# A change to a kernel

A Trainium2 kernel in raw Bass. Each change is traced through the code before it is run; then its result is given, and at the end why.

## The inputs

From the reference program:

~~~python
kernel_name = 'mk_conv_seq_d1_conv_nhwc768_1b4fcf'
_drawn_inputs = setup_inputs
def setup_inputs(seed: int = 0):
    np.random.seed(seed)
    _w = jnp.asarray
    def _rec_inputs():
        import jax
        import jax.numpy as jnp
        _gk = jax.random.key(seed)
        x = -4.65e-05 + 0.9999 * jax.random.normal(jax.random.fold_in(_gk, 1), (4, 128, 128, 768), jnp.float32)
        return x
    x = _rec_inputs()
    def _L0_conv_setup():
        import jax, jax.numpy as jnp
        import numpy as np
        HIDDEN = 768
        NUM_BLOCKS = 8
        BLOCK = HIDDEN // NUM_BLOCKS
        FACTOR = 1
        LAMBDA = 0.01
        SCALE = 0.02
        def _softshrink(v, lam):
            return jnp.sign(v) * jnp.maximum(jnp.abs(v) - lam, 0.0)
        key = jax.random.key(seed)
        k0, k1, k2, k3, k4 = jax.random.split(key, 5)
        B, H, W, C = (4, 128, 128, HIDDEN)
        x = jax.random.normal(k0, (B, H, W, C), dtype=jnp.float32)
        w1 = SCALE * jax.random.normal(k1, (2, NUM_BLOCKS, BLOCK, BLOCK * FACTOR), dtype=jnp.float32)
        b1 = SCALE * jax.random.normal(k2, (2, NUM_BLOCKS, BLOCK * FACTOR), dtype=jnp.float32)
        w2 = SCALE * jax.random.normal(k3, (2, NUM_BLOCKS, BLOCK * FACTOR, BLOCK), dtype=jnp.float32)
        b2 = SCALE * jax.random.normal(k4, (2, NUM_BLOCKS, BLOCK), dtype=jnp.float32)
        return {'x': x, 'w1': w1, 'b1': b1, 'w2': w2, 'b2': b2}
    _L0_conv_all = _L0_conv_setup()
    _L0_conv_in = {k: v for k, v in _L0_conv_all.items() if k in ('w1', 'b1', 'w2', 'b2', )}
    del _L0_conv_all
    return {
        "x": x,
        "L0_conv_w1": _L0_conv_in["w1"],
        "L0_conv_b1": _L0_conv_in["b1"],
        "L0_conv_w2": _L0_conv_in["w2"],
        "L0_conv_b2": _L0_conv_in["b2"],
    }
def setup_inputs(seed=0):
    import zlib
    import numpy as np
    out = dict(_drawn_inputs(seed))
    spreads = {}
    factors = {'L0_conv_b1': 8.0}
    for name, (base, spread) in spreads.items():
        noise = np.random.default_rng([zlib.crc32(name.encode()), seed]).standard_normal(out[name].shape)
        drawn = base * np.exp(spread * noise) if base else spread * noise
        out[name] = jnp.asarray(drawn.astype(out[name].dtype))
    for name, factor in factors.items():
        out[name] = (out[name] * factor).astype(out[name].dtype)
    return out
~~~

## The kernel

This version passes the check below.

~~~python
from contextlib import ExitStack
import numpy as np
import concourse.bass as bass
from concourse import mybir
F32 = mybir.dt.float32
F32R = mybir.dt.float32r
ALU = mybir.AluOpType
ACT = mybir.ActivationFunctionType
IMAGES, SIZE, HIDDEN, BLOCKS = 4, 128, 768, 8
BLOCK = HIDDEN // BLOCKS
UNITS = IMAGES * BLOCKS
HALF = SIZE // 2
LAMBDA = 0.01
FW_EVEN, FW_ODD, FH, IH, FLIP_RE, FLIP_IM, IW_COS, IW_SIN = (slice(SIZE * i, SIZE * (i + 1)) for i in range(8))
GROUPS = [(1, 2, 3, 4), (0, None, HALF, None)] + [tuple(range(k, k + 4)) for k in range(5, HALF - 3, 4)]
GROUPS += [(HALF - 3, HALF - 2, HALF - 1, None)]
NS = len(GROUPS)
REAL = 1
PITCH = SIZE + 4
A_SLOTS = 4
NA = SIZE // A_SLOTS
CHUNK = 4
NQ = BLOCK // CHUNK
RING = 3
LAG = RING - 1
F_SLOTS = [(0, HALF + 1), (HALF + 1, SIZE)]
FQ = len(F_SLOTS)
NF = NQ * FQ
PIECES = [(1, 16), (17, 32), (33, 48), (49, HALF - 1)]
ROWS = [[(0, 17), (112, 128)], [(17, 33), (96, 112)], [(33, 49), (80, 96)], [(49, 80)]]
NP = len(PIECES)
FOLD_ROWS = 8
NFOLD = 2 * NP
NROWS = sum(map(len, ROWS))
A_ORDER = [g for i in range(NA // 2) for g in (i, NA - 1 - i)]
SEGMENTS = [(0, 0, BLOCK, 0, 0), (0, BLOCK, SIZE, 1, 0), (1, 0, HALF, 1, SIZE - BLOCK), (1, HALF, SIZE, 0, 0),
            (2, 0, BLOCK - HALF, 0, HALF), (2, BLOCK - HALF, SIZE, 1, 0)]
W2_COLUMNS = [tile * 2 * BLOCK for tile, *_ in SEGMENTS]
NEGATED = [(BLOCK, SIZE, 0), (0, HALF, 2 * BLOCK), (BLOCK - HALF, HALF, 4 * BLOCK), (HALF, SIZE, 4 * BLOCK)]
def constants():
    k = np.arange(SIZE)
    cos = np.cos(2 * np.pi * np.outer(k, k) / SIZE)
    sin = np.sin(2 * np.pi * np.outer(k, k) / SIZE)
    kw = np.arange(1, HALF)
    even, odd = np.zeros((SIZE, SIZE)), np.zeros((SIZE, SIZE))
    even[:, 0], even[:, 1] = cos[:, 0], cos[:, HALF]
    odd[:, -2], odd[:, -1] = cos[:, 0], cos[:, HALF]
    for w in kw:
        re = 4 * ((w - 1) // 2) + (w - 1) % 2
        im = re + (2 if w < HALF - 1 else 1)
        even[:, 2 + re], even[:, 2 + im] = cos[:, w], -sin[:, w]
        odd[:, re], odd[:, im] = sin[:, w], cos[:, w]
    fh = np.concatenate([cos[:HALF + 1], sin[HALF + 1:]])
    fh[[0, HALF]] /= 2
    ih = np.concatenate([cos[:, :HALF + 1], -sin[:, HALF + 1:]], axis=1)
    iw_cos, iw_sin = np.zeros((SIZE, SIZE)), np.zeros((SIZE, SIZE))
    iw_cos[-2], iw_cos[-1] = cos[0], cos[HALF]
    iw_sin[-2], iw_sin[-1] = -cos[0], -cos[HALF]
    iw_cos[0:-2:2], iw_cos[1:-2:2] = 2 * cos[kw], -2 * sin[kw]
    iw_sin[0:-2:2], iw_sin[1:-2:2] = -2 * sin[kw], -2 * cos[kw]
    flip = np.eye(SIZE)[(-k) % SIZE]
    scale = 1.0 / SIZE
    parts = [even * scale, odd * scale, fh, ih, (np.eye(SIZE) + flip) / 2, (np.eye(SIZE) - flip) / 2,
             iw_cos * scale, iw_sin * scale]
    return np.concatenate(parts, axis=1).astype(np.float32)
def fourier_mlp(nc, x, w1, b1, w2, b2, dft, out):
    with ExitStack() as ctx:
        def sb(name, shape, dtype=F32):
            return ctx.enter_context(nc.sbuf_tensor(name, shape, dtype))
        def sem(name):
            return ctx.enter_context(nc.semaphore(name))
        xs = [sb(f"x{i}", [SIZE, SIZE, BLOCK]) for i in range(2)]
        spectrum = sb("spectrum", [SIZE, SIZE * PITCH])
        U = spectrum[:, :].rearrange("p (s j) -> p s j", j=PITCH)
        whole = [sb(f"whole{i}", [SIZE, 2, SIZE, 2]) for i in range(2)]
        halved = [sb(f"halved{i}", [SIZE, SIZE, 2]) for i in range(2)]
        mixed = [sb(f"mixed{i}", [SIZE, 2, 2, 2 * BLOCK]) for i in range(2)]
        hidden = sb("hidden", [SIZE, 2, 2, SIZE])
        middle = sb("middle", [SIZE, 2, SIZE])
        excess = sb("excess", [SIZE, BLOCK, 8])
        real_kw = sb("real_kw", [SIZE, BLOCK, 6])
        sums_high, sums_low = (sb(f"sums_{x}", [SIZE, RING, SIZE, CHUNK], F32R) for x in ("high", "low"))
        doubled = sb("doubled", [SIZE, FOLD_ROWS, BLOCK])
        mats = sb("mats", [SIZE, 6 * SIZE])
        iw_high, iw_low = (sb(f"iw_{x}", [SIZE, 2, SIZE], F32R) for x in ("high", "low"))
        w1_whole = [sb(f"w1_whole{i}", [SIZE, 2, BLOCK]) for i in range(2)]
        w1_halved = [sb(f"w1_halved{i}", [SIZE, 2, BLOCK]) for i in range(2)]
        w2t = [sb(f"w2t{i}", [SIZE, 6 * BLOCK]) for i in range(2)]
        over = sb("over", [SIZE, 1])
        b1t = [sb(f"b1t{i}", [SIZE, 3]) for i in range(2)]
        LOW_ROW = 32
        b2t = [sb(f"b2t{i}", [LOW_ROW + 1, 2 * BLOCK]) for i in range(2)]
        b2_high = sb("b2_high", [LOW_ROW + 1, 2 * BLOCK], F32R)
        b2_parts = sb("b2_parts", [SIZE, 2 * BLOCK], F32R)
        picks = sb("picks", [SIZE, SIZE], F32R)
        b2_rows = [sb(f"b2_rows{i}", [SIZE, 2, BLOCK]) for i in range(2)]
        psum = ctx.enter_context(nc.psum_tensor("psum", [SIZE, 8, 512], F32))
        def bank(i, p=SIZE, n=512):
            return psum[0:p, i, 0:n]
        E_BANKS, F_BANKS = 3, [0, 1, 7]
        F_LAST = {NF - 3: 4, NF - 2: 5, NF - 1: 0}
        AHEAD = 2
        def bank_a(at):
            return bank(2 + at if at < AHEAD else 4 + at % 4, BLOCK)
        def bank_b(k):
            return bank(k // 2)[:, (k % 2) * 2 * BLOCK:(k % 2 + 1) * 2 * BLOCK]
        both_b = psum[:, 0:2, 0:4 * BLOCK].rearrange("p y (i o) -> p i y o", i=2)
        bank_c = bank(2).rearrange("p (y i h) -> p y i h", y=2, i=2)
        middle_c = bank(3, SIZE, 2 * SIZE).rearrange("p (i h) -> p i h", i=2)
        def bank_d(s):
            pair = psum[:, 4 + 2 * (s % 2):6 + 2 * (s % 2), :].rearrange("p y n -> p (y n)")
            return pair.rearrange("p (q n) -> p q n", q=8)[:, :, 0:BLOCK]
        def rows_d(s):
            return 8 if None not in GROUPS[s] else 6
        def parts_d(s):
            return bank_d(s).rearrange("p q c -> p c q")[:, :, 0:rows_d(s)]
        bank_flip = bank(0, SIZE, 2 * BLOCK).rearrange("p (k c) -> p k c", k=2)
        def bank_e(q):
            return bank(4 + q % E_BANKS).rearrange("p (c h) -> p h c", h=SIZE)
        def bank_f(q, j):
            lo, hi = F_SLOTS[j]
            k = q * FQ + j
            return bank(F_LAST.get(k, F_BANKS[k % len(F_BANKS)]), SIZE, (hi - lo) * CHUNK).rearrange("p (h c) -> p h c", c=CHUNK)
        x_loaded = [[sem(f"x_loaded{i}_{p}") for p in range(NP)] for i in range(2)]
        x_folded = [sem(f"x_folded{i}") for i in range(2)]
        x_stored = [sem(f"x_stored{i}") for i in range(2)]
        w_loaded = [sem(f"w_loaded{i}") for i in range(2)]
        W_LOADS = 7 + 3 * len(SEGMENTS) + 3
        W_SIGNS = 2 + len(NEGATED)
        mats_loaded, iw_loaded = sem("mats_loaded"), sem("iw_loaded")
        iw_split = sem("iw_split")
        padding_set = sem("padding_set")
        w_negated = sem("w_negated")
        middle_done = sem("middle_done")
        u_zeroed = sem("u_zeroed")
        whole_gathered, halved_gathered = sem("whole_gathered"), sem("halved_gathered")
        a_done, a_copied = sem("a_done"), sem("a_copied")
        b_done, b_copied = sem("b_done"), sem("b_copied")
        c_done, relu_done = sem("c_done"), sem("relu_done")
        d_done, excess_done, shrunk = sem("d_done"), sem("excess_done"), sem("shrunk")
        b2_split, seeded = sem("b2_split"), sem("seeded")
        flip_done, flip_copied = sem("flip_done"), sem("flip_copied")
        e_done, high_copied, low_copied = sem("e_done"), sem("high_copied"), sem("low_copied")
        f_done, f_added = sem("f_done"), sem("f_added")
        pool_steps, dve_sums = sem("pool_steps"), sem("dve_sums")
        unfold_even, unfolded = sem("unfold_even"), sem("unfolded")
        block = ctx.enter_context(nc.Block())
        PAIRS = UNITS // 2
        PER_IMAGE = BLOCKS // 2
        def channels(m, par):
            return bass.ds((m % PER_IMAGE) * (2 * BLOCK) + par * BLOCK, BLOCK)
        def pixels(t, m, par):
            return t[m // PER_IMAGE].rearrange("h w c -> w h c")[:, :, channels(m, par)]
        def mirrored(t, lo, hi):
            return t[:, SIZE - hi:SIZE - lo + 1, :][:, ::-1, :]
        def columns(s):
            return [k for k, kw in enumerate(GROUPS[s]) if kw is not None]
        def pairs(s):
            return 1 if GROUPS[s][1] is None else 2
        @block.sync
        def _(sp):
            def load_x(m, par):
                src = pixels(x, m, par)
                for p, rows in enumerate(ROWS):
                    for lo, hi in rows:
                        sp.dma_start(xs[par][:, lo:hi, :], src[:, lo:hi, :]).then_inc(x_loaded[par][p], 16)
            def load_w(m, par):
                blk = (m % PER_IMAGE) * 2 + par
                def put(dst, src):
                    sp.dma_start(dst, src).then_inc(w_loaded[par], 16)
                put(w1_whole[par][0:BLOCK], w1[:, blk].rearrange("r i o -> i r o"))
                for t, lo, rows in ((w1_whole, BLOCK, slice(HALF, BLOCK)), (w1_halved, 0, slice(0, HALF)),
                                    (w1_halved, HALF, slice(0, HALF))):
                    for half in range(2):
                        put(t[par][lo:lo + rows.stop - rows.start, half], w1[half ^ 1, blk, rows])
                for (tile, lo, hi, r, c), col in zip(SEGMENTS, W2_COLUMNS):
                    rows = slice(c, c + hi - lo)
                    for half in range(2):
                        put(w2t[par][lo:hi, col + half * BLOCK:col + (half + 1) * BLOCK], w2[half ^ r, blk, rows])
                    with nc.allow_non_contiguous_dma(reason="a bias on each partition"):
                        put(b1t[par][lo:hi, tile:tile + 1], b1[r, blk, rows].unsqueeze(1))
                put(b2_rows[par][:, :, :], b2[:, blk].partition_broadcast(SIZE))
                for row in (0, LOW_ROW):
                    put(b2t[par][row:row + 1, :].rearrange("p (r c) -> p r c", r=2), b2[:, blk].unsqueeze(0))
            def store(m, par):
                dst = pixels(out, m, par)
                for i, rows in enumerate(ROWS):
                    sp.wait_ge(unfolded, (m * 2 + par) * NP + (i + 1))
                    for lo, hi in rows:
                        sp.dma_start(dst[:, lo:hi, :], xs[par][:, lo:hi, :]).then_inc(x_stored[par], 16)
            sp.dma_start(mats[:, :], dft[:, 0:6 * SIZE]).then_inc(mats_loaded, 16)
            sp.dma_start(excess[:, :, :].rearrange("p a b -> p (a b)")[:, 0:2 * SIZE],
                         dft[:, 6 * SIZE:]).then_inc(iw_loaded, 16)
            load_x(0, 0)
            load_w(0, 0)
            load_x(0, 1)
            load_w(0, 1)
            with sp.Fori(0, PAIRS - 1) as m:
                for par in range(2):
                    store(m, par)
                    sp.wait_ge(x_stored[par], (m + 1) * (16 * NROWS))
                    load_x(m + 1, par)
                    load_w(m + 1, par)
            for par in range(2):
                store(PAIRS - 1, par)
            for par in range(2):
                sp.wait_ge(x_stored[par], PAIRS * 16 * NROWS)
        @block.gpsimd
        def _(pool):
            def fold(m, par):
                t = xs[par]
                steps = (m * 2 + par - 1) * (2 * NFOLD)
                for i in range(NFOLD):
                    lo, hi = i * FOLD_ROWS + 1, min((i + 1) * FOLD_ROWS, HALF - 1)
                    if i % 2 == 0:
                        pool.wait_ge(x_loaded[par][i // 2], (m + 1) * (16 * len(ROWS[i // 2])))
                    up, down, twice = t[:, lo:hi + 1, :], mirrored(t, lo, hi), doubled[:, 0:hi + 1 - lo]
                    if i > 0:
                        pool.wait_ge(x_folded[par], m * NFOLD + i)
                    pool.tensor_tensor(twice, down, down, ALU.add).then_inc(pool_steps, 1)
                    pool.tensor_tensor(up, up, down, ALU.add).then_inc(pool_steps, 1)
                    ends = t[:, 0:1] if i == 0 else t[:, HALF:HALF + 1]
                    if i in (0, NFOLD - 1):
                        pool.tensor_tensor(ends, ends, ends, ALU.add)
                    pool.wait_ge(pool_steps, steps + 2 * (i + 1))
                    pool.tensor_tensor(down, up, twice, ALU.subtract).then_inc(x_folded[par], 1)
            fold(0, 1)
            with pool.Fori(1, PAIRS) as m:
                for par in range(2):
                    pool.wait_ge(x_folded[1 - par], (m + par) * NFOLD)
                    fold(m, par)
        @block.scalar
        def _(act):
            def gather(s):
                w, h, first = whole[s % 2], halved[s % 2], GROUPS[s][0]
                if s == REAL:
                    re, im = (U[:, :, j:j + 2].rearrange("p s k -> p k s") for j in (2, SIZE + 2))
                    act.activation(w[0:BLOCK, :, :, 0], re[0:BLOCK], ACT.Copy)
                    act.activation(w[BLOCK:SIZE, :, :, 0], im[HALF:BLOCK], ACT.Copy).then_inc(whole_gathered, 1)
                    act.activation(h[0:HALF, :, 0], im[0:HALF, 0], ACT.Copy)
                    act.activation(h[HALF:SIZE, :, 0], im[0:HALF, 1], ACT.Copy).then_inc(halved_gathered, 1)
                    return
                j = 2 + 2 * first
                if GROUPS[s][3] is None:
                    act.activation(w[0:BLOCK, 0], U[0:BLOCK, :, j:j + 2], ACT.Copy)
                    act.activation(w[BLOCK:SIZE, 0], U[HALF:BLOCK, :, j + 2:j + 4], ACT.Copy)
                    act.activation(w[0:BLOCK, 1, :, 0], U[0:BLOCK, :, j + 4], ACT.Copy)
                    act.activation(w[BLOCK:SIZE, 1, :, 0], U[HALF:BLOCK, :, j + 5], ACT.Copy).then_inc(whole_gathered, 1)
                    act.activation(h[0:HALF], U[0:HALF, :, j + 2:j + 4], ACT.Copy)
                    act.activation(h[HALF:SIZE, :, 0], U[0:HALF, :, j + 5], ACT.Copy).then_inc(halved_gathered, 1)
                    return
                parts = U[:, :, j:j + 8].rearrange("p s (y c r) -> p c y s r", y=2, c=2)
                act.activation(w[0:BLOCK], parts[0:BLOCK, 0], ACT.Copy)
                act.activation(w[BLOCK:SIZE], parts[HALF:BLOCK, 1], ACT.Copy).then_inc(whole_gathered, 1)
                act.activation(h[0:HALF], parts[0:HALF, 1, 0], ACT.Copy)
                act.activation(h[HALF:SIZE], parts[0:HALF, 1, 1], ACT.Copy).then_inc(halved_gathered, 1)
            with act.Fori(0, PAIRS) as m:
                for par in range(2):
                    n = m * 2 + par
                    for i, g in enumerate(A_ORDER):
                        act.wait_ge(a_done, n * NA + (i + 1))
                        src = bank_a(i).rearrange("p (s j) -> p s j", s=A_SLOTS)
                        lo = g * A_SLOTS
                        if lo < HALF:
                            last = act.activation(U[0:BLOCK, lo:lo + A_SLOTS, 2:SIZE + 2], src, ACT.Copy)
                        elif lo == HALF:
                            act.activation(U[0:BLOCK, lo:lo + 1, 2:SIZE + 2], src[:, 0:1], ACT.Copy)
                            last = act.activation(U[0:BLOCK, lo + 1:lo + A_SLOTS, 4:SIZE + 4], src[:, 1:], ACT.Copy)
                        else:
                            last = act.activation(U[0:BLOCK, lo:lo + A_SLOTS, 4:SIZE + 4], src, ACT.Copy)
                        last.then_inc(a_copied, 1)
                    act.wait_ge(u_zeroed, n + 2)
                    act.wait_ge(a_copied, n * NA + NA)
                    gather(0)
                    act.wait_ge(w_loaded[par], (m + 1) * W_LOADS * 16)
                    for s in range(NS + 2):
                        if s + 1 < NS:
                            if s >= 1:
                                act.wait_ge(b_done, n * NS + s)
                            gather(s + 1)
                        if s >= 2:
                            t = s - 2
                            act.wait_ge(d_done, n * NS + (t + 1))
                            if t >= 1:
                                act.wait_ge(shrunk, n * NS + t)
                            act.activation(excess[:, :, 0:rows_d(t)], parts_d(t), ACT.Relu,
                                           bias=over[:, 0:1]).then_inc(excess_done, 1)
                        if 1 <= s <= NS:
                            t = s - 1
                            act.wait_ge(c_done, n * NS + (t + 1))
                            act.activation(hidden[:, 0, 0:pairs(t)], bank_c[:, 0, 0:pairs(t)], ACT.Relu, bias=b1t[par][:, 0:1])
                            k = pairs(t) if None not in GROUPS[t] else 1
                            act.activation(hidden[:, 1, 0:k], bank_c[:, 1, 0:k], ACT.Relu,
                                           bias=b1t[par][:, 2:3]).then_inc(relu_done, 1)
                    act.wait_ge(flip_done, n + 1)
                    act.activation(U[:, 0:BLOCK, SIZE + 2:].rearrange("p c k -> p k c"), bank_flip,
                                   ACT.Copy).then_inc(flip_copied, 1)
                    for q in range(NQ):
                        act.wait_ge(e_done, n * NQ + (q + 1))
                        act.activation(sums_high[:, q % RING], bank_e(q), ACT.Copy).then_inc(high_copied, 1)
        @block.vector
        def _(dve):
            dve.memset(over[:, :], -LAMBDA).then_inc(padding_set, 1)
            dve.memset(b2_parts[:, :].bitcast(F32), 0.0).then_inc(padding_set, 1)
            dve.memset(picks[:, :].bitcast(F32), 0.0).then_inc(padding_set, 1)
            dve.wait_ge(padding_set, 3)
            for row in (0, LOW_ROW):
                dve.memset(picks[row:row + 1, :].bitcast(F32), 1.0).then_inc(padding_set, 1)
            iw = excess[:, :, :].rearrange("p a b -> p (a b)")[:, 0:2 * SIZE].rearrange("p (a b) -> p a b", a=2)
            dve.wait_ge(iw_loaded, 16)
            dve.tensor_copy(iw_high[:, :, :], iw).then_inc(iw_split, 1)
            dve.wait_ge(iw_split, 1)
            dve.tensor_tensor(iw_low[:, :, :], iw, iw_high[:, :, :], ALU.subtract).then_inc(iw_split, 1)
            t = xs[0]
            for i, (lo, hi) in enumerate(PIECES):
                up, down = t[:, lo:hi + 1, :], mirrored(t, lo, hi)
                dve.wait_ge(x_loaded[0][i], 16 * len(ROWS[i]))
                dve.tensor_tensor(up, up, down, ALU.add).then_inc(dve_sums, 1)
                ends = t[:, 0:1] if i == 0 else t[:, HALF:HALF + 1]
                if i in (0, NP - 1):
                    dve.tensor_tensor(ends, ends, ends, ALU.add)
                dve.wait_ge(dve_sums, i + 1)
                dve.scalar_tensor_tensor(down, down, -2.0, up, op0=ALU.mult, op1=ALU.add).then_inc(x_folded[0], 2)
            dve.memset(U[0:BLOCK, HALF + 1:SIZE, 2:4], 0.0).then_inc(u_zeroed, 1)
            with dve.Fori(0, PAIRS) as m:
                for par in range(2):
                    n = m * 2 + par
                    x_unit = xs[par]
                    dve.memset(U[0:BLOCK, 0:HALF + 1, SIZE + 2:SIZE + 4], 0.0).then_inc(u_zeroed, 1)
                    dve.wait_ge(w_loaded[par], (m + 1) * W_LOADS * 16)
                    for part in (w1_whole[par][BLOCK:SIZE, 0], w1_halved[par][:, 0]):
                        dve.tensor_scalar(part, part, -1.0, None, ALU.mult).then_inc(w_negated, 1)
                    for lo, hi, col in NEGATED:
                        part = w2t[par][lo:hi, col:col + BLOCK]
                        dve.tensor_scalar(part, part, -1.0, None, ALU.mult).then_inc(w_negated, 1)
                    dve.tensor_copy(b2_parts[0:1, :], b2t[par][0:1, :]).then_inc(b2_split, 1)
                    dve.tensor_copy(b2_high[LOW_ROW:, :], b2t[par][LOW_ROW:, :]).then_inc(b2_split, 1)
                    dve.wait_ge(b2_split, n * 3 + 2)
                    dve.tensor_tensor(b2_parts[LOW_ROW:LOW_ROW + 1, :], b2t[par][LOW_ROW:, :], b2_high[LOW_ROW:, :],
                                      ALU.subtract).then_inc(b2_split, 1)
                    for s in range(NS + 2):
                        if s < NS:
                            k = pairs(s)
                            dve.wait_ge(b_done, n * NS + (s + 1))
                            dve.tensor_copy(mixed[s % 2][:, 0:k], both_b[:, 0:k]).then_inc(b_copied, 1)
                        if s >= 2:
                            t, rows = s - 2, rows_d(s - 2)
                            dve.wait_ge(excess_done, n * NS + (t + 1))
                            j = 2 + 2 * GROUPS[t][0]
                            dst = real_kw[:, :, :] if t == REAL else U[:, 0:BLOCK, j:j + rows]
                            dve.scalar_tensor_tensor(dst, parts_d(t), LAMBDA, excess[:, :, 0:rows], op0=ALU.add,
                                                     op1=ALU.min).then_inc(shrunk, 1)
                        if 1 <= s <= NS:
                            t = s - 1
                            dve.wait_ge(c_done, n * NS + (t + 1))
                            dve.tensor_scalar(middle[:, 0:pairs(t)], middle_c[:, 0:pairs(t)], b1t[par][:, 1:2], 0.0,
                                              ALU.add, ALU.max).then_inc(middle_done, 1)
                        if 2 <= s < NS:
                            k = rows_d(s) // 2
                            dve.wait_ge(shrunk, n * NS + (s - 1))
                            dve.tensor_copy(bank_d(s).rearrange("p (k r) c -> p k r c", r=2)[:, 0:k],
                                            b2_rows[par][:, :, :].unsqueeze(1).broadcast_to([SIZE, k, 2, BLOCK])).then_inc(seeded, 1)
                    for q in range(NQ + LAG):
                        if q < NQ:
                            dve.wait_ge(high_copied, n * NQ + (q + 1))
                            dve.tensor_tensor(sums_low[:, q % RING], bank_e(q), sums_high[:, q % RING],
                                              ALU.subtract).then_inc(low_copied, 1)
                        if q >= LAG:
                            c = (q - LAG) * CHUNK
                            for j, (lo, hi) in enumerate(F_SLOTS):
                                dve.wait_ge(f_done, n * NF + ((q - LAG) * FQ + (j + 1)))
                                part = x_unit[:, lo:hi, c:c + CHUNK]
                                dve.scalar_tensor_tensor(part, part, 0.5, bank_f(q - LAG, j), op0=ALU.mult,
                                                         op1=ALU.add).then_inc(f_added, 1)
                    dve.wait_ge(f_added, n * NF + NF)
                    for i in range(NP + 1):
                        if i < NP:
                            lo, hi = PIECES[i]
                            dve.tensor_tensor(x_unit[:, lo:hi + 1, :], x_unit[:, lo:hi + 1, :], mirrored(x_unit, lo, hi),
                                              ALU.add).then_inc(unfold_even, 1)
                        if i > 0:
                            lo, hi = PIECES[i - 1]
                            dve.wait_ge(unfold_even, n * NP + i)
                            dve.scalar_tensor_tensor(mirrored(x_unit, lo, hi), mirrored(x_unit, lo, hi), -2.0,
                                                     x_unit[:, lo:hi + 1, :], op0=ALU.mult,
                                                     op1=ALU.add).then_inc(unfolded, 1)
        @block.tensor
        def _(pe):
            def mat(columns):
                return mats[:, columns]
            def stage_a(m, par, n, first, end):
                for at, g in list(enumerate(A_ORDER))[first:end]:
                    if at % (NA // NP) == 0:
                        pe.wait_ge(x_folded[par], m * NFOLD + 2 * (at // (NA // NP) + 1))
                    if at >= AHEAD + 4:
                        pe.wait_ge(a_copied, n * NA + (at - 3))
                    if at == 3:
                        pe.wait_ge(f_added, n * NF)
                    for i in range(A_SLOTS):
                        slot = g * A_SLOTS + i
                        last = pe.matmul(bank_a(at)[:, i * SIZE:(i + 1) * SIZE], xs[par][:, slot, :],
                                         mat(FW_EVEN if slot <= HALF else FW_ODD), start=True, stop=True)
                    last.then_inc(a_done, 1)
            def stage_b_whole(par, n, s):
                if s == 0:
                    pe.wait_ge(w_negated, (n + 1) * W_SIGNS)
                    pe.wait_ge(f_added, n * NF)
                else:
                    pe.wait_ge(b_copied, n * NS + s)
                pe.wait_ge(whole_gathered, n * NS + (s + 1))
                for k in columns(s):
                    pe.matmul(bank_b(k), whole[s % 2][:, k // 2, :, k % 2], w1_whole[par][:, :, :].rearrange("p r o -> p (r o)"),
                              start=k % 2 == 0, stop=False, skip_group_check=True)
            def stage_b_halved(par, n, s):
                pe.wait_ge(halved_gathered, n * NS + (s + 1))
                for i in range(2):
                    for y in range(2):
                        if i + 2 * y in columns(s):
                            rows = slice(y * HALF, (y + 1) * HALF)
                            last = pe.matmul(bank_b(i + 2 * y), halved[s % 2][rows, :, i],
                                             w1_halved[par][rows, :, :].rearrange("p r o -> p (r o)"),
                                             start=False, stop=True, skip_group_check=True)
                last.then_inc(b_done, 1)
            def stage_c(n, s):
                pe.wait_ge(b_copied, n * NS + (s + 1))
                if s >= 1:
                    pe.wait_ge(relu_done, n * NS + s)
                    pe.wait_ge(middle_done, n * NS + s)
                for i in range(pairs(s)):
                    flat = mixed[s % 2][:, i].rearrange("p y o -> p (y o)")
                    out = [bank_c[:, 0, i], middle_c[:, i], bank_c[:, 1, i]]
                    for tile in range(3 if i + 2 in columns(s) else 2):
                        last = pe.matmul(out[tile], flat[:, tile * SIZE:(tile + 1) * SIZE], mat(FH), start=True, stop=True)
                last.then_inc(c_done, 1)
            def sums_d(s, k):
                return bank_d(s)[:, 2 * k:2 * k + 2]
            def w2_tile(par, rows, tile):
                return w2t[par][rows, tile * 2 * BLOCK:(tile + 1) * 2 * BLOCK].rearrange("p (r c) -> p r c", r=2)
            def stage_d_outer(par, n, s):
                if s == 0:
                    pe.wait_ge(b2_split, n * 3 + 3)
                pe.wait_ge(relu_done, n * NS + (s + 1))
                if s >= 2:
                    pe.wait_ge(seeded, n * (NS - 2) + (s - 1))
                else:
                    bias = b2_parts[:, :].rearrange("p (r c) -> p r c", r=2).unsqueeze(1).broadcast_to([SIZE, 2, 2, BLOCK])
                    for y in range(2):
                        pe.matmul(bank_d(s)[:, 4 * y:4 * y + 4].rearrange("p (k r) c -> p k r c", r=2), picks[:, :], bias,
                                  start=True, stop=False, skip_group_check=True)
                for k in columns(s):
                    pe.matmul(sums_d(s, k), hidden[:, k // 2, k % 2], w2_tile(par, slice(0, SIZE), 2 * (k // 2)),
                              start=False, stop=False, skip_group_check=True)
            def stage_d_middle(par, n, s):
                pe.wait_ge(middle_done, n * NS + (s + 1))
                for i in range(2):
                    for y in range(2):
                        if i + 2 * y in columns(s):
                            rows = slice(y * HALF, (y + 1) * HALF)
                            last = pe.matmul(sums_d(s, i + 2 * y), middle[rows, i], w2_tile(par, rows, 1),
                                             start=False, stop=True, skip_group_check=True)
                last.then_inc(d_done, 1)
            def flip(n):
                pe.wait_ge(shrunk, n * NS + (REAL + 1))
                pe.matmul(bank_flip, mat(FLIP_RE), real_kw[:, :, 0::4].rearrange("p c k -> p k c"), start=True, stop=False)
                pe.matmul(bank_flip, mat(FLIP_IM), real_kw[:, :, 1::4].rearrange("p c k -> p k c"), start=False, stop=True).then_inc(flip_done, 1)
            def stage_e(n, q):
                if q == 0:
                    pe.wait_ge(shrunk, n * NS + NS)
                    pe.wait_ge(flip_copied, n + 1)
                for i in range(CHUNK):
                    last = pe.matmul(bank_e(q)[:, :, i], U[:, q * CHUNK + i, 4:], mat(IH), start=True, stop=True)
                last.then_inc(e_done, 1)
            def stage_f(n, q):
                pe.wait_ge(low_copied, n * NQ + (q + 1))
                for j, (lo, hi) in enumerate(F_SLOTS):
                    k = q * FQ + j
                    if k == NF - 1:
                        pe.wait_ge(f_added, n * NF + (NF - 5))
                    elif k >= len(F_BANKS) and k not in F_LAST:
                        pe.wait_ge(f_added, n * NF + (k - len(F_BANKS) + 1))
                    high, low = sums_high[:, q % RING, lo:hi], sums_low[:, q % RING, lo:hi]
                    pe.matmul(bank_f(q, j), iw_high[:, j], high, start=True, stop=False)
                    pe.matmul(bank_f(q, j), iw_high[:, j], low, start=False, stop=False)
                    pe.matmul(bank_f(q, j), iw_low[:, j], high, start=False, stop=True).then_inc(f_done, 1)
            pe.wait_ge(iw_split, 2)
            pe.wait_ge(mats_loaded, 16)
            pe.wait_ge(padding_set, 5)
            with pe.Fori(0, PAIRS) as m:
                for par in range(2):
                    n = m * 2 + par
                    stage_a(m, par, n, AHEAD * par, NA)
                    for s in range(NS + 2):
                        if s < NS:
                            stage_b_whole(par, n, s)
                        if s >= 2:
                            stage_d_outer(par, n, s - 2)
                            stage_d_middle(par, n, s - 2)
                        if s < NS:
                            stage_b_halved(par, n, s)
                        if 1 <= s <= NS:
                            stage_c(n, s - 1)
                        if s == NS:
                            flip(n)
                    if par == 0:
                        stage_a(m, 1, n + 1, 0, AHEAD)
                    for q in range(NQ + LAG):
                        if q < NQ:
                            stage_e(n, q)
                        if q >= LAG:
                            stage_f(n, q - LAG)
INPUTS = ["x", "L0_conv_w1", "L0_conv_b1", "L0_conv_w2", "L0_conv_b2"]
def kernel(**inputs):
    import concourse.bacc as bacc
    from concourse.bass_utils import run_bass_kernel_spmd
    nc = bacc.Bacc("TRN2", target_bir_lowering=False, num_devices=1, dynamic_dma_scratch_size=1024)
    arrays = {name: np.ascontiguousarray(inputs[name]) for name in INPUTS}
    arrays["dft"] = constants()
    args = [nc.dram_tensor(name, a.shape, F32, kind="ExternalInput").ap() for name, a in arrays.items()]
    out = nc.dram_tensor("out", arrays["x"].shape, F32, kind="ExternalOutput").ap()
    fourier_mlp(nc, *args, out)
    result = run_bass_kernel_spmd(nc, [arrays], core_ids=[0])
    return result.results[0]["out"]
~~~

## The check

Each version is built for the chip and then run in the instruction-level simulator with its race detector on. The run must end, and the outputs must be finite and agree with the reference within bounds. A version can fail by a data race, a semaphore race, a deadlock, NaN or inf, wrong values, a read of memory that it has not written, or a refusal by the build. The simulator fills memory that was never written with NaN and refuses most reads of bytes that still belong to an earlier tile.

## Change 1, to the kernel above

~~~diff
--- before.py
+++ after.py
@@ -33,6 +33,8 @@
 NFOLD = 2 * NP
 NROWS = sum(map(len, ROWS))
 A_ORDER = [g for i in range(NA // 2) for g in (i, NA - 1 - i)]
+EARLY = 24
+INNER = (EARLY // 2 * A_SLOTS, SIZE - EARLY // 2 * A_SLOTS)
 SEGMENTS = [(0, 0, BLOCK, 0, 0), (0, BLOCK, SIZE, 1, 0), (1, 0, HALF, 1, SIZE - BLOCK), (1, HALF, SIZE, 0, 0),
             (2, 0, BLOCK - HALF, 0, HALF), (2, BLOCK - HALF, SIZE, 1, 0)]
 W2_COLUMNS = [tile * 2 * BLOCK for tile, *_ in SEGMENTS]
@@ -75,8 +77,8 @@
         whole = [sb(f"whole{i}", [SIZE, 2, SIZE, 2]) for i in range(2)]
         halved = [sb(f"halved{i}", [SIZE, SIZE, 2]) for i in range(2)]
         mixed = [sb(f"mixed{i}", [SIZE, 2, 2, 2 * BLOCK]) for i in range(2)]
-        hidden = sb("hidden", [SIZE, 2, 2, SIZE])
-        middle = sb("middle", [SIZE, 2, SIZE])
+        hidden = [sb(f"hidden{i}", [SIZE, 2, 2, SIZE]) for i in range(2)]
+        middle = [sb(f"middle{i}", [SIZE, 2, SIZE]) for i in range(2)]
         excess = sb("excess", [SIZE, BLOCK, 8])
         real_kw = sb("real_kw", [SIZE, BLOCK, 6])
         sums_high, sums_low = (sb(f"sums_{x}", [SIZE, RING, SIZE, CHUNK], F32R) for x in ("high", "low"))
@@ -102,9 +104,12 @@
         AHEAD = 2
         def bank_a(at):
             return bank(2 + at if at < AHEAD else 4 + at % 4, BLOCK)
-        def bank_b(k):
-            return bank(k // 2)[:, (k % 2) * 2 * BLOCK:(k % 2 + 1) * 2 * BLOCK]
-        both_b = psum[:, 0:2, 0:4 * BLOCK].rearrange("p y (i o) -> p i y o", i=2)
+        def banks_b(s):
+            return 6 if s == 1 else 0
+        def bank_b(s, k):
+            return bank(banks_b(s) + k // 2)[:, (k % 2) * 2 * BLOCK:(k % 2 + 1) * 2 * BLOCK]
+        def both_b(s):
+            return psum[:, banks_b(s):banks_b(s) + 2, 0:4 * BLOCK].rearrange("p y (i o) -> p i y o", i=2)
         bank_c = bank(2).rearrange("p (y i h) -> p y i h", y=2, i=2)
         middle_c = bank(3, SIZE, 2 * SIZE).rearrange("p (i h) -> p i h", i=2)
         def bank_d(s):
@@ -133,6 +138,7 @@
         w_negated = sem("w_negated")
         middle_done = sem("middle_done")
         u_zeroed = sem("u_zeroed")
+        early_gathered, first_halved = sem("early_gathered"), sem("first_halved")
         whole_gathered, halved_gathered = sem("whole_gathered"), sem("halved_gathered")
         a_done, a_copied = sem("a_done"), sem("a_copied")
         b_done, b_copied = sem("b_done"), sem("b_copied")
@@ -155,6 +161,9 @@
             return t[:, SIZE - hi:SIZE - lo + 1, :][:, ::-1, :]
         def columns(s):
             return [k for k, kw in enumerate(GROUPS[s]) if kw is not None]
+        def first_parts(lo, hi):
+            j = 2 + 2 * GROUPS[0][0]
+            return U[:, lo:hi, j:j + 8].rearrange("p s (y c r) -> p c y s r", y=2, c=2)
         def pairs(s):
             return 1 if GROUPS[s][1] is None else 2
         @block.sync
@@ -241,6 +250,11 @@
                     act.activation(h[HALF:SIZE, :, 0], im[0:HALF, 1], ACT.Copy).then_inc(halved_gathered, 1)
                     return
                 j = 2 + 2 * first
+                if s == 0:
+                    parts = first_parts(*INNER)
+                    act.activation(w[0:BLOCK, :, slice(*INNER)], parts[0:BLOCK, 0], ACT.Copy)
+                    act.activation(w[BLOCK:SIZE, :, slice(*INNER)], parts[HALF:BLOCK, 1], ACT.Copy).then_inc(whole_gathered, 1)
+                    return
                 if GROUPS[s][3] is None:
                     act.activation(w[0:BLOCK, 0], U[0:BLOCK, :, j:j + 2], ACT.Copy)
                     act.activation(w[BLOCK:SIZE, 0], U[HALF:BLOCK, :, j + 2:j + 4], ACT.Copy)
@@ -278,20 +292,23 @@
                             if s >= 1:
                                 act.wait_ge(b_done, n * NS + s)
                             gather(s + 1)
-                        if s >= 2:
-                            t = s - 2
-                            act.wait_ge(d_done, n * NS + (t + 1))
-                            if t >= 1:
-                                act.wait_ge(shrunk, n * NS + t)
-                            act.activation(excess[:, :, 0:rows_d(t)], parts_d(t), ACT.Relu,
-                                           bias=over[:, 0:1]).then_inc(excess_done, 1)
-                        if 1 <= s <= NS:
-                            t = s - 1
-                            act.wait_ge(c_done, n * NS + (t + 1))
-                            act.activation(hidden[:, 0, 0:pairs(t)], bank_c[:, 0, 0:pairs(t)], ACT.Relu, bias=b1t[par][:, 0:1])
-                            k = pairs(t) if None not in GROUPS[t] else 1
-                            act.activation(hidden[:, 1, 0:k], bank_c[:, 1, 0:k], ACT.Relu,
-                                           bias=b1t[par][:, 2:3]).then_inc(relu_done, 1)
+                        for stage in ("sums", "tiles") if s < NS else ("tiles", "sums"):
+                            if stage == "sums" and s >= 2:
+                                t = s - 2
+                                act.wait_ge(d_done, n * NS + (t + 1))
+                                if t >= 1:
+                                    act.wait_ge(shrunk, n * NS + t)
+                                act.activation(excess[:, :, 0:rows_d(t)], parts_d(t), ACT.Relu,
+                                               bias=over[:, 0:1]).then_inc(excess_done, 1)
+                            if stage == "tiles" and 1 <= s <= NS:
+                                t = s - 1
+                                act.wait_ge(c_done, n * NS + (t + 1))
+                                tiles = hidden[t % 2]
+                                act.activation(tiles[:, 0, 0:pairs(t)], bank_c[:, 0, 0:pairs(t)], ACT.Relu,
+                                               bias=b1t[par][:, 0:1]).then_inc(relu_done, 1)
+                                k = pairs(t) if None not in GROUPS[t] else 1
+                                act.activation(tiles[:, 1, 0:k], bank_c[:, 1, 0:k], ACT.Relu,
+                                               bias=b1t[par][:, 2:3]).then_inc(relu_done, 1)
                     act.wait_ge(flip_done, n + 1)
                     act.activation(U[:, 0:BLOCK, SIZE + 2:].rearrange("p c k -> p k c"), bank_flip,
                                    ACT.Copy).then_inc(flip_copied, 1)
@@ -338,23 +355,35 @@
                     dve.wait_ge(b2_split, n * 3 + 2)
                     dve.tensor_tensor(b2_parts[LOW_ROW:LOW_ROW + 1, :], b2t[par][LOW_ROW:, :], b2_high[LOW_ROW:, :],
                                       ALU.subtract).then_inc(b2_split, 1)
+                    dve.wait_ge(a_copied, n * NA + EARLY)
+                    for lo, hi in ((0, INNER[0]), (INNER[1], SIZE)):
+                        parts = first_parts(lo, hi)
+                        dve.tensor_copy(whole[0][0:BLOCK, :, lo:hi], parts[0:BLOCK, 0])
+                        dve.tensor_copy(whole[0][BLOCK:SIZE, :, lo:hi], parts[HALF:BLOCK, 1]).then_inc(early_gathered, 1)
+                        for y in range(2):
+                            dve.tensor_copy(halved[0][y * HALF:(y + 1) * HALF, lo:hi], parts[0:HALF, 1, y])
+                    dve.wait_ge(a_copied, n * NA + NA)
+                    parts = first_parts(*INNER)
+                    dve.tensor_copy(halved[0][0:HALF, slice(*INNER)], parts[0:HALF, 1, 0])
+                    dve.tensor_copy(halved[0][HALF:SIZE, slice(*INNER)], parts[0:HALF, 1, 1]).then_inc(first_halved, 1)
                     for s in range(NS + 2):
                         if s < NS:
                             k = pairs(s)
                             dve.wait_ge(b_done, n * NS + (s + 1))
-                            dve.tensor_copy(mixed[s % 2][:, 0:k], both_b[:, 0:k]).then_inc(b_copied, 1)
-                        if s >= 2:
-                            t, rows = s - 2, rows_d(s - 2)
-                            dve.wait_ge(excess_done, n * NS + (t + 1))
-                            j = 2 + 2 * GROUPS[t][0]
-                            dst = real_kw[:, :, :] if t == REAL else U[:, 0:BLOCK, j:j + rows]
-                            dve.scalar_tensor_tensor(dst, parts_d(t), LAMBDA, excess[:, :, 0:rows], op0=ALU.add,
-                                                     op1=ALU.min).then_inc(shrunk, 1)
-                        if 1 <= s <= NS:
-                            t = s - 1
-                            dve.wait_ge(c_done, n * NS + (t + 1))
-                            dve.tensor_scalar(middle[:, 0:pairs(t)], middle_c[:, 0:pairs(t)], b1t[par][:, 1:2], 0.0,
-                                              ALU.add, ALU.max).then_inc(middle_done, 1)
+                            dve.tensor_copy(mixed[s % 2][:, 0:k], both_b(s)[:, 0:k]).then_inc(b_copied, 1)
+                        for stage in ("sums", "tiles") if s < NS else ("tiles", "sums"):
+                            if stage == "sums" and s >= 2:
+                                t, rows = s - 2, rows_d(s - 2)
+                                j = 2 + 2 * GROUPS[t][0]
+                                dst = real_kw[:, :, :] if t == REAL else U[:, 0:BLOCK, j:j + rows]
+                                dve.wait_ge(excess_done, n * NS + (t + 1))
+                                dve.scalar_tensor_tensor(dst, parts_d(t), LAMBDA, excess[:, :, 0:rows], op0=ALU.add,
+                                                         op1=ALU.min).then_inc(shrunk, 1)
+                            if stage == "tiles" and 1 <= s <= NS:
+                                t = s - 1
+                                dve.wait_ge(c_done, n * NS + (t + 1))
+                                dve.tensor_scalar(middle[t % 2][:, 0:pairs(t)], middle_c[:, 0:pairs(t)], b1t[par][:, 1:2], 0.0,
+                                                  ALU.add, ALU.max).then_inc(middle_done, 1)
                         if 2 <= s < NS:
                             k = rows_d(s) // 2
                             dve.wait_ge(shrunk, n * NS + (s - 1))
@@ -405,26 +434,30 @@
                 if s == 0:
                     pe.wait_ge(w_negated, (n + 1) * W_SIGNS)
                     pe.wait_ge(f_added, n * NF)
-                else:
-                    pe.wait_ge(b_copied, n * NS + s)
+                    pe.wait_ge(early_gathered, n * 2 + 2)
+                elif s >= 2:
+                    pe.wait_ge(b_copied, n * NS + (s if s > 2 else 1))
                 pe.wait_ge(whole_gathered, n * NS + (s + 1))
                 for k in columns(s):
-                    pe.matmul(bank_b(k), whole[s % 2][:, k // 2, :, k % 2], w1_whole[par][:, :, :].rearrange("p r o -> p (r o)"),
+                    pe.matmul(bank_b(s, k), whole[s % 2][:, k // 2, :, k % 2], w1_whole[par][:, :, :].rearrange("p r o -> p (r o)"),
                               start=k % 2 == 0, stop=False, skip_group_check=True)
             def stage_b_halved(par, n, s):
-                pe.wait_ge(halved_gathered, n * NS + (s + 1))
+                if s == 0:
+                    pe.wait_ge(first_halved, n + 1)
+                else:
+                    pe.wait_ge(halved_gathered, n * (NS - 1) + s)
                 for i in range(2):
                     for y in range(2):
                         if i + 2 * y in columns(s):
                             rows = slice(y * HALF, (y + 1) * HALF)
-                            last = pe.matmul(bank_b(i + 2 * y), halved[s % 2][rows, :, i],
+                            last = pe.matmul(bank_b(s, i + 2 * y), halved[s % 2][rows, :, i],
                                              w1_halved[par][rows, :, :].rearrange("p r o -> p (r o)"),
                                              start=False, stop=True, skip_group_check=True)
                 last.then_inc(b_done, 1)
             def stage_c(n, s):
                 pe.wait_ge(b_copied, n * NS + (s + 1))
                 if s >= 1:
-                    pe.wait_ge(relu_done, n * NS + s)
+                    pe.wait_ge(relu_done, n * (2 * NS) + 2 * s)
                     pe.wait_ge(middle_done, n * NS + s)
                 for i in range(pairs(s)):
                     flat = mixed[s % 2][:, i].rearrange("p y o -> p (y o)")
@@ -439,7 +472,7 @@
             def stage_d_outer(par, n, s):
                 if s == 0:
                     pe.wait_ge(b2_split, n * 3 + 3)
-                pe.wait_ge(relu_done, n * NS + (s + 1))
+                pe.wait_ge(relu_done, n * (2 * NS) + (2 * s + 1))
                 if s >= 2:
                     pe.wait_ge(seeded, n * (NS - 2) + (s - 1))
                 else:
@@ -448,7 +481,9 @@
                         pe.matmul(bank_d(s)[:, 4 * y:4 * y + 4].rearrange("p (k r) c -> p k r c", r=2), picks[:, :], bias,
                                   start=True, stop=False, skip_group_check=True)
                 for k in columns(s):
-                    pe.matmul(sums_d(s, k), hidden[:, k // 2, k % 2], w2_tile(par, slice(0, SIZE), 2 * (k // 2)),
+                    if k == 2:
+                        pe.wait_ge(relu_done, n * (2 * NS) + (2 * s + 2))
+                    pe.matmul(sums_d(s, k), hidden[s % 2][:, k // 2, k % 2], w2_tile(par, slice(0, SIZE), 2 * (k // 2)),
                               start=False, stop=False, skip_group_check=True)
             def stage_d_middle(par, n, s):
                 pe.wait_ge(middle_done, n * NS + (s + 1))
@@ -456,10 +491,11 @@
                     for y in range(2):
                         if i + 2 * y in columns(s):
                             rows = slice(y * HALF, (y + 1) * HALF)
-                            last = pe.matmul(sums_d(s, i + 2 * y), middle[rows, i], w2_tile(par, rows, 1),
+                            last = pe.matmul(sums_d(s, i + 2 * y), middle[s % 2][rows, i], w2_tile(par, rows, 1),
                                              start=False, stop=True, skip_group_check=True)
                 last.then_inc(d_done, 1)
             def flip(n):
+                pe.wait_ge(b_copied, n * NS + NS)
                 pe.wait_ge(shrunk, n * NS + (REAL + 1))
                 pe.matmul(bank_flip, mat(FLIP_RE), real_kw[:, :, 0::4].rearrange("p c k -> p k c"), start=True, stop=False)
                 pe.matmul(bank_flip, mat(FLIP_IM), real_kw[:, :, 1::4].rearrange("p c k -> p k c"), start=False, stop=True).then_inc(flip_done, 1)
@@ -492,15 +528,16 @@
                     for s in range(NS + 2):
                         if s < NS:
                             stage_b_whole(par, n, s)
+                        if s == NS:
+                            flip(n)
+                            stage_c(n, NS - 1)
                         if s >= 2:
                             stage_d_outer(par, n, s - 2)
                             stage_d_middle(par, n, s - 2)
                         if s < NS:
                             stage_b_halved(par, n, s)
-                        if 1 <= s <= NS:
+                        if 1 <= s < NS:
                             stage_c(n, s - 1)
-                        if s == NS:
-                            flip(n)
                     if par == 0:
                         stage_a(m, 1, n + 1, 0, AHEAD)
                     for q in range(NQ + LAG):
~~~

### Trace

1. The diff in order.
   - Adds `EARLY = 24` and `INNER`.
   - `hidden` and `middle` become pairs.
   - `bank_b(s, k)` and `both_b(s)` put group 1 in banks 6 and 7.
   - Adds semaphores `early_gathered`, `first_halved`, and the view `first_parts`.
   - ACT `gather(0)` fills only the inner slots of `whole[0]`.
   - ACT splits `relu_done` into two increments and orders "tiles" before "sums" once `s >= NS`.
   - DVE gathers the rest of group 0, with the same reordering.
   - PE: new waits in stages B, C and D, `flip` waits on `b_copied`, and at `s == NS` the order is flip, C(16), D(15).

2. Constants. `range(5, 61, 4)` gives 14 groups, so NS = 17. `INNER` = (12*4, 128-48) = (48, 80). The first 24 entries of `A_ORDER` are g = 0..11 and 31..20, which are slots 0..47 and 80..127. Outer ranges (0,48) and (80,128) match exactly.

3. Space. New bytes per partition: 2048 + 1024. Full sum: xs 98304, spectrum 67584, whole 4096, halved 2048, mixed 6144, hidden 4096, middle 2048, excess 3072, real_kw 2304, sums 12288, doubled 3072, mats 3072, iw 2048, w1 3072, w2t 4608, over and b1t about 96 padded, b2t 1536, b2_high 768, b2_parts 768, picks 512, b2_rows 1536. Total 223072. The Trainium skill's SBUF page gives 224 KiB active, 229376 bytes; less the kernel's 1024 bytes of scratch leaves 228352. It fits by about 5,100.

4. Shapes of the DVE gather. `first_parts` takes columns 4:12, viewed p c y s r. `parts[0:BLOCK, 0]` is [96, 2, n, 2], as is `whole[0][0:BLOCK, :, lo:hi]`. The second copy goes from partitions 64..95 to 96..127, the halved copies from 0..63 to 0..63 or 64..127. Each has one SBUF input and quadrant-aligned starts. The old `gather` used the same 4:12 mapping for both halves of U. Legal and equal in meaning.

5. Does the early read see written U? `dve.wait_ge(a_copied, n * NA + EARLY)` covers slots 0..47 and 80..127; columns 4:12 are touched by neither zeroing memset. The ACT copies still to run write slots 48..79. The inner halved read follows `a_copied` n*32+32. Every source is written first.

6. Can DVE overwrite `whole[0]` or `halved[0]` while the previous unit uses them? Their last reader is B(16), and DVE passed `b_done` for that group before copying `mixed`. ACT's gather(16) write precedes B(16) through its gather semaphores. ACT's inner write follows `c_done` for C(16), issued after B(16). The ACT and DVE columns are disjoint. Closed for both writers.

7. Does PE B(0) wait for all pieces? Outer whole: `early_gathered` n*2+2, the second increment, after both first-range and second-range copies. Inner whole: `whole_gathered` n*17+1. Halved: `first_halved` n+1, the last DVE copy. The unsignalled copies precede it on the strict-FIFO queue. ACT's gather(2), which rewrites slot 0, waits `b_done` n*17+1. `halved_gathered` now increments 16 times per unit; group 1 waits n*16+1 and group 16 waits n*16+16, which agree.

8. Group 1 in banks 6 and 7. The last A banks there are at=30 and 31; `whole_gathered` n*17+2 comes after ACT waited all 32 copies. Banks 0 and 1 may be read by DVE meanwhile: different banks. B(2) returns to banks 0 and 1 after `b_copied` +1; B(3) waits +3, B(16) waits +16. D(1) writes 6 and 7 at iteration 3, after C(1) at iteration 2 waited `b_copied` +2. No bank conflict.

9. Are the written-bits right for DVE seeds in banks 6 and 7? B(1) clears and sets bits there, but D(1)'s two bias matmuls then run with `start=True` over all four 96-column rows of each bank and all 128 partitions. Later seeds at s=3,5,... find those bits set, so they accumulate.

10. `hidden`/`middle` pairs. ACT rewrites `hidden[t%2]` after C(t), issued at iteration t+1; its old reader D(t-2) is issued at iteration t. The Trainium skill's TensorE page says matmuls complete in program order, so `c_done` covers D(t-2). At the end, C(16) is placed before D(15), but reader D(14) is at iteration 16, still earlier. The same holds for `middle`.

11. `relu_done` counts: two per group, 34 per unit. C(s) waits 2s, so both copies of bank 2 are read out. D(s) waits 2s+1 for k 0 and 1, and 2s+2 at k=2. Groups 1 and 16 both contain k=2, and k=3 always follows it. C(16) waits 32, D(16) waits 33 then 34. Each hidden half is written before its use.

12. Tail of a unit, for a cycle. DVE iteration 16 copies mixed (b_copied 17), shrinks 14, does middle 15. PE flip needs b_copied 17 and shrunk 2, C(16) needs relu 32 and middle 16, all from iteration 16. ACT and DVE then take tiles 16 on c_done 17. D(15) needs middle_done 16; ACT sums 15 need d_done 16 and shrunk 15. DVE shrinks 15, then D(16), excess 16, shrunk 17. No cycle.

13. Head of a unit. DVE now blocks on `a_copied` before stage B. Stage A needs `x_folded`, earlier `f_added`, and ACT copies; the loads need `unfolded` of earlier units. `u_zeroed` and `w_negated` are issued before DVE's new wait. Nothing in stage A needs a later DVE instruction.

14. Bank reuse after reordering. `flip` writes bank 0, whose B(16) data is read out at b_copied 17, now waited explicitly. Early `stage_a` writes banks 2 and 3 after D(16) waited relu 34 and middle_done 17. E starts after shrunk 17 and `flip_copied`. F's bank 0 follows `low_copied`, behind ACT's flip copy.

15. Weighing. No fault appears. The riskiest new access is group 1's products in banks 6 and 7, between A and D; it is closed by `whole_gathered` before and C(1)'s `b_copied` wait after. The split gather of `whole[0]` is next, closed by `early_gathered`. The forecast is that the version passes.

Verdict before the run: it passes the check (chance of passing: 93 in 100).

### Result

The version passed the check. It also gave the right result on a Trainium2 chip.

## Why change 1 passed

A near version failed with a semaphore race:

~~~text
SemaphoreRace: PE (I-3124) waits for semaphore $123 halved_gathered >= 1, which can be met by DVE (I-1781) (incremented it to 1) and also by Activation (I-859) (incremented it to 2): on hardware the wait may pass after either.
~~~

From that version to this one (the hunks that bear on the fault; 5 others are left out):

~~~diff
--- before.py
+++ after.py
@@ -141,5 +139,5 @@
         middle_done = sem("middle_done")
         u_zeroed = sem("u_zeroed")
-        early_gathered = sem("early_gathered")
+        early_gathered, first_halved = sem("early_gathered"), sem("first_halved")
         whole_gathered, halved_gathered = sem("whole_gathered"), sem("halved_gathered")
         a_done, a_copied = sem("a_done"), sem("a_copied")
@@ -369,5 +366,5 @@
                     parts = first_parts(*INNER)
                     dve.tensor_copy(halved[0][0:HALF, slice(*INNER)], parts[0:HALF, 1, 0])
-                    dve.tensor_copy(halved[0][HALF:SIZE, slice(*INNER)], parts[0:HALF, 1, 1]).then_inc(halved_gathered, 1)
+                    dve.tensor_copy(halved[0][HALF:SIZE, slice(*INNER)], parts[0:HALF, 1, 1]).then_inc(first_halved, 1)
                     for s in range(NS + 2):
                         if s < NS:
@@ -447,5 +443,8 @@
                               start=k % 2 == 0, stop=False, skip_group_check=True)
             def stage_b_halved(par, n, s):
-                pe.wait_ge(halved_gathered, n * NS + (s + 1))
+                if s == 0:
+                    pe.wait_ge(first_halved, n + 1)
+                else:
+                    pe.wait_ge(halved_gathered, n * (NS - 1) + s)
                 for i in range(2):
                     for y in range(2):
~~~

The easiest place to break is the handover of `halved[0]` for group 0. ACT filled it before; now DVE does, while ACT still fills the halved tiles of groups 1 to 16. In the near version both engines increment `halved_gathered`, and PE's first wait is `n * NS + (s + 1)`, which is 1. At s = 0 ACT runs `gather(1)` with no wait on DVE's copies. Its increment can therefore arrive before DVE's and let `stage_b_halved` read inner slots 48 to 79 of `halved[0]` before DVE has written them. The message names that wait, `halved_gathered >= 1`, which DVE or Activation can meet.

Here the last DVE copy increments `first_halved`, and PE waits `pe.wait_ge(first_halved, n + 1)`. `halved_gathered` is left to ACT alone: 16 increments per unit, waited for as `n * (NS - 1) + s`, so 1 to 16 in the first unit. Each count then names one copy on one in-order queue. The outer whole pieces have their own DVE semaphore `early_gathered`, and the inner whole piece has ACT's `whole_gathered`. The outer halved copies carry no increment of their own; they are issued before the last DVE copy on the same queue, so `first_halved` covers them. The rule, that a wait's count must not be reachable by another engine's unordered increment in place of one that the wait counts, comes from the message; the code shows why it matters.

The trace in hindsight. The forecast was right. Step 7 decided it: it ties group 0 to `first_halved` n+1 and recounts `halved_gathered` as 16 per unit. It never states that `halved_gathered` has one incrementing engine, the property the near version lacked, and step 15 ranks banks 6 and 7 as riskier. Step 12 is false in a detail: "all from iteration 16" includes "shrunk 2", but group 1 is shrunk at DVE iteration s = 3. Its finding of no cycle stands. The space total of 223072 bytes recounts correctly. The pass settles for the simulator, and the chip run agrees for its output, the doubts over space, the new banks and the reordered tail.

To carry over. When part of a gather moves to another engine, check that the semaphore for its consumer is incremented by one engine only, or that each increment a wait does not count is ordered after that wait or after the increments it counts. Then recount every wait on the old semaphore for its smaller number of increments per unit.
